# A change to a kernel

A Trainium2 kernel in raw Bass. Each change is traced through the code before it is run; then its result is given, and at the end why.

## The inputs

From the reference program:

~~~python
kernel_name = 'mk_adaln_d1_jaxref_r4_f4c4b8'
_drawn_inputs = setup_inputs
def setup_inputs(seed: int=0):
    np.random.seed(seed)
    _w = jnp.asarray
    def _L0_attn_setup():
        import jax, jax.numpy as jnp
        import numpy as np
        B, N, D_IN, D_OUT, H = (2, 512, 256, 256, 16)
        HEAD_DIM = D_OUT // H
        key = jax.random.key(seed)
        ks = jax.random.split(key, 8)
        s = 0.02
        return {'x': jax.random.normal(ks[0], (B, N, D_IN), dtype=jnp.float32), 'Wq': jax.random.normal(ks[1], (D_IN, D_OUT), dtype=jnp.float32) * s, 'Wk': jax.random.normal(ks[2], (D_IN, D_OUT), dtype=jnp.float32) * s, 'Wv': jax.random.normal(ks[3], (D_IN, D_OUT), dtype=jnp.float32) * s, 'Wo': jax.random.normal(ks[4], (D_OUT, D_OUT), dtype=jnp.float32) * s, 'bo': jnp.zeros((D_OUT,), dtype=jnp.float32), 'w': jax.random.uniform(ks[5], (H,), dtype=jnp.float32), 'v': jax.random.uniform(ks[6], (H,), dtype=jnp.float32)}
    _L0_attn_in = _L0_attn_setup()
    def _L0_ffn_setup():
        import jax, jax.numpy as jnp
        import numpy as np
        B, S, D = (4, 1024, 256)
        DD = 4 * D
        N_EXPERTS = 8
        CAPACITY = 1.0
        LN_EPS = 1e-05
        key = jax.random.key(seed)
        ks = jax.random.split(key, 8)
        s1 = 1.0 / np.sqrt(D)
        s2 = 1.0 / np.sqrt(DD)
        return {'x': jax.random.normal(ks[0], (B, S, D), jnp.float32), 'gate_w': jax.random.normal(ks[1], (N_EXPERTS, D), jnp.float32) * 0.02, 'ln_w': jnp.ones((D,), jnp.float32), 'ln_b': jnp.zeros((D,), jnp.float32), 'fc1s': jax.random.normal(ks[2], (N_EXPERTS, DD, D), jnp.float32) * s1, 'b1s': jax.random.normal(ks[3], (N_EXPERTS, DD), jnp.float32) * s1, 'fc2s': jax.random.normal(ks[4], (N_EXPERTS, D, DD), jnp.float32) * s2, 'b2s': jax.random.normal(ks[5], (N_EXPERTS, D), jnp.float32) * s2}
    _L0_ffn_in = _L0_ffn_setup()
    _L0_c = _w((lambda *s: np.random.randn(*s).astype(np.float32) * 0.05)(2, 256))
    _L0_wmod = _w((lambda *s: np.random.randn(*s).astype(np.float32) * 0.05)(256, 6 * 256) * 256 ** (-0.5))
    _d = {'L0_attn_x': _L0_attn_in['x'], 'L0_attn_Wq': _L0_attn_in['Wq'], 'L0_attn_Wk': _L0_attn_in['Wk'], 'L0_attn_Wv': _L0_attn_in['Wv'], 'L0_attn_Wo': _L0_attn_in['Wo'], 'L0_attn_bo': _L0_attn_in['bo'], 'L0_attn_w': _L0_attn_in['w'], 'L0_attn_v': _L0_attn_in['v'], 'L0_ffn_gate_w': _L0_ffn_in['gate_w'], 'L0_ffn_ln_w': _L0_ffn_in['ln_w'], 'L0_ffn_ln_b': _L0_ffn_in['ln_b'], 'L0_ffn_fc1s': _L0_ffn_in['fc1s'], 'L0_ffn_b1s': _L0_ffn_in['b1s'], 'L0_ffn_fc2s': _L0_ffn_in['fc2s'], 'L0_ffn_b2s': _L0_ffn_in['b2s'], 'L0_c': _L0_c, 'L0_wmod': _L0_wmod}
    _x0 = _d['L0_attn_x']
    _d['L0_attn_x'] = jax.random.normal(jax.random.fold_in(jax.random.key(seed), 1), (2, 2048, 256), dtype=_x0.dtype)
    del _x0
    return _d
def setup_inputs(seed=0):
    import zlib
    import numpy as np
    out = dict(_drawn_inputs(seed))
    spreads = {'L0_attn_bo': (0.0, 0.322), 'L0_ffn_ln_w': (1.0, 0.6), 'L0_ffn_ln_b': (0.0, 2.0)}
    factors = {'L0_attn_Wq': 8.0,
     'L0_attn_Wk': 8.0,
     'L0_attn_Wv': 8.0,
     'L0_attn_Wo': 8.0,
     'L0_attn_w': 8.0,
     'L0_attn_v': 8.0,
     'L0_ffn_b1s': 49.429,
     'L0_ffn_b2s': 64.0}
    for name, (base, spread) in spreads.items():
        noise = np.random.default_rng([zlib.crc32(name.encode()), seed]).standard_normal(out[name].shape)
        drawn = base * np.exp(spread * noise) if base else spread * noise
        out[name] = jnp.asarray(drawn.astype(out[name].dtype))
    for name, factor in factors.items():
        out[name] = (out[name] * factor).astype(out[name].dtype)
    return out
~~~

## The kernel

This version passes the check below. Parts that the changes do not touch are left out, as marked.

~~~python
from contextlib import ExitStack
import concourse.bass as bass
from concourse import mybir
F32 = mybir.dt.float32
BF16 = mybir.dt.bfloat16
I32 = mybir.dt.int32
U32 = mybir.dt.uint32
ALU = mybir.AluOpType
ACT = mybir.ActivationFunctionType
AX = mybir.AxisListType
P = 128
B, N, D = 2, 2048, 256
H = 16
HD = D // H
TOK = B * N
NT = TOK // P
BT = N // P
KC = D // P
E = 8
F = 4 * D
FC = F // P
CAP = TOK // E
EC = CAP // P
EPS = 1e-5
NW = D + E
# ... lines 26 to 35 left out
def adaln_block(nc, x, c_t, wmod, wq, wk, wv, wo, bo, dist_w, dist_v, gate_t, ln_w, ln_b,
                fc1_t, b1, fc2_t, b2, consts, out):
    ctx = ExitStack()
    with ctx:
        def sb(name, shape, dt=F32):
            return ctx.enter_context(nc.sbuf_tensor(name, shape, dt))
        def ps(name, shape, dt=F32):
            return ctx.enter_context(nc.psum_tensor(name, shape, dt))
# ... lines 44 to 48 left out
        normed = dram("normed", (TOK, NW), F32)
# ... lines 50 to 52 left out
        region_a = sb("region_a", [P, 8192])
# ... lines 54 to 69 left out
        tile_of = bconst[:, C_TILE:C_TILE + NT * E]
# ... lines 71 to 75 left out
        gate_sb = sb("gate_sb", [P, KC, E + 1])
        lnw_sb = sb("lnw_sb", [P, KC])
        lnb_sb = sb("lnb_sb", [P, KC])
        b1_sb = sb("b1_sb", [P, E, FC])
# ... lines 80 to 84 left out
        loaded = [ctx.enter_context(nc.semaphore("loaded0")), ctx.enter_context(nc.semaphore("loaded1"))]
        compacted = [ctx.enter_context(nc.semaphore("compacted0")), ctx.enter_context(nc.semaphore("compacted1"))]
        inverted = ctx.enter_context(nc.semaphore("inverted"))
        compact = sb("compact", [P, B, BT])
        spread = [ctx.enter_context(nc.semaphore("spread0")), ctx.enter_context(nc.semaphore("spread1"))]
        dumped = [ctx.enter_context(nc.semaphore("dumped0")), ctx.enter_context(nc.semaphore("dumped1"))]
        ld_heads = [ctx.enter_context(nc.semaphore(f"ld_heads{g}")) for g in range(NG)]
        ctx_normed = ctx.enter_context(nc.semaphore("ctx_normed"))
        biased = ctx.enter_context(nc.semaphore("biased"))
        ld_x2 = [ctx.enter_context(nc.semaphore(f"ld_x2_{i}")) for i in range(4)]
# ... lines 95 to 108 left out
        def load_inverse(sp, g, k):
            src = inverse[k * (H // KC):(k + 1) * (H // KC), g * GW:(g + 1) * GW]
            src = bass.AP(tensor=src.tensor, offset=src.offset, ap=[src.ap[0], [0, HD], src.ap[1]])
# ... lines 112 to 121 left out
        def add_bias(nc, pool, g):
# ... lines 123 to 125 left out
            nc.gpsimd.tensor_tensor(part, part, bo_gated[:, g // (NG // B), :].unsqueeze(1).to_broadcast([P, LN_GROUP, D]),
                                    ALU.add).then_inc(biased, 1)
        def dump(eng, pv_saved_sem, need, sums, h, j, quads, order):
            eng.wait_ge(pv_saved_sem, need)
            for q in quads:
                long, short = (j // 2 * BT + t[j % 2][q] for t in order)
                dst = heads_out[h, 0:HD + 1, long * P:(long + 1) * P]
                dst = bass.AP(tensor=dst.tensor, offset=dst.offset, ap=[dst.ap[0], [(short - long) * P, 2], dst.ap[1]])
                eng.dma_start(dst, sums[VW * q:VW * q + HD + 1, j % 2, :, :]).then_inc(dumped[j % 2], 16)
        def load_head(sp, h, b):
            t0 = b * N
            for first, s, copies in ((0, 0, 3), (3, 1, 3), (6, 2, 2)):
                src = q_split[s, bass.ds(h * HD, HD), t0:t0 + N]
                src = bass.AP(tensor=src.tensor, offset=src.offset, ap=[[0, copies], *src.ap])
                sp.dma_start(stacks[first * HD:(first + copies) * HD, b, 0, :], src).then_inc(loaded[b], 16)
            for first, count in ((0, 3), (3, 3), (6, 2)):
                src = k_split[0:count, bass.ds(h * HD, HD), t0:t0 + N]
                sp.dma_start(stacks[first * HD:(first + count) * HD, b, 1, :], src).then_inc(loaded[b], 16)
            src = factor_rows[bass.ds(h, 1), 0:N]
            sp.dma_start(factors[:, b, :], bass.AP(tensor=src.tensor, offset=src.offset, ap=[[1, P], [1, N]])).then_inc(loaded[b], 16)
        with ExitStack() as st, nc.Block() as block:
            sem = lambda name: st.enter_context(nc.semaphore(name))
            ld_x = [sem(f"ld_x{i}") for i in range(4)]
            vblock_set = sem("vblock_set")
            ld_c, ld_mod, ld_rows, ld_ident, ld_bo = sem("ld_c"), sem("ld_mod"), sem("ld_rows"), sem("ld_ident"), sem("ld_bo")
            ld_rest, ld_w, ld_dist = sem("ld_rest"), sem("ld_w"), sem("ld_dist")
            silu_exp, silu_done, modt_mm, modt_done = sem("silu_exp"), sem("silu_done"), sem("modt_mm"), sem("modt_done")
            bc_mm, gates_done = sem("bc_mm"), sem("gates_done")
            dist_iota, dist_exp, dist_done = sem("dist_iota"), sem("dist_exp"), sem("dist_done")
            dve_step, var_done, sqrt_done, xn_done = sem("dve_step"), sem("var_done"), sem("sqrt_done"), sem("xn_done")
            xt_mm, ht0_done, ht1_done = sem("xt_mm"), sem("ht0_done"), sem("ht1_done")
            proj_mm, part1, rest1, part2, part3 = sem("proj_mm"), sem("part1"), sem("rest1"), sem("part2"), sem("part3")
            val_mm, val_done, consts_done = sem("val_mm"), sem("val_done"), sem("consts_done")
            st_split, st_dist = [sem(f"st_split{i}") for i in range(4)], sem("st_dist")
            PB, SPLITS = 3, 4
            psum_xt = st.enter_context(nc.psum_tensor("psum_xt", [P, KC, GW], F32))
            psum_proj = st.enter_context(nc.psum_tensor("psum_proj", [P, PB, GW], F32))
            psum_rows = st.enter_context(nc.psum_tensor("psum_rows", [P, 2, D], F32))
            psum_val = st.enter_context(nc.psum_tensor("psum_val", [P, 2, 2, D], F32))
# ... lines 165 to 170 left out
            parts = [r[:, at:at + PW].bitcast(BF16).rearrange("p (s t) -> p s t", s=3)
                     for r, at in ((region_o, 768), (region_o, 768 + PW), (region_t, N), (region_t, N + PW))]
# ... lines 173 to 178 left out
            cs = st.enter_context(nc.sbuf_tensor("cs", [P, 4, KC, B], F32))
            dw_sb = st.enter_context(nc.sbuf_tensor("dw_sb", [P, 4], F32))
            bo_sb = st.enter_context(nc.sbuf_tensor("bo_sb", [P, D], F32))
            stats = st.enter_context(nc.sbuf_tensor("stats", [P, NT, 6], F32))
# ... lines 183 to 213 left out
            def _(pool):
# ... lines 215 to 222 left out
                pool.dma_start(gate_sb[:, :, 0:E], gate_t.rearrange("(k p) e -> p k e", p=P)).then_inc(ld_rest, 16)
                pool.dma_start(lnw_sb[:, :], ln_w).then_inc(ld_rest, 16)
                pool.dma_start(lnb_sb[:, :], ln_b).then_inc(ld_rest, 16)
                pool.dma_start(b1_sb[:, :, :], b1.rearrange("p (e f) -> p e f", e=E)).then_inc(ld_rest, 16)
# ... lines 227 to 232 left out
                nc.gpsimd.memset(gate_sb[:, :, E:E + 1], -1.0 / D)
# ... lines 234 to 249 left out
            def _(act):
# ... lines 251 to 253 left out
                for i, v in enumerate((dist_w, dist_v)):
                    act.dma_start(dw_sb[:, i:i + 1], bass.AP(tensor=v.tensor, offset=v.offset, ap=[[0, P // H], *v.ap])).then_inc(ld_dist, 16)
                act.dma_start(wmod_sb[:, :, 2 * D:], wmod_v[:, :, 2 * D:]).then_inc(ld_rows, 16)
                act.dma_start(bo_sb[:, :], bass.AP(tensor=bo.tensor, offset=bo.offset, ap=[[0, P], [1, D]])).then_inc(ld_bo, 16)
# ... lines 258 to 298 left out
            def _(dve):
# ... lines 300 to 304 left out
                def silu():
# ... lines 306 to 309 left out
                    dve.sem_inc(silu_done, 1)
# ... lines 311 to 337 left out
                def transposed(g):
# ... lines 339 to 341 left out
                    nc.vector.tensor_scalar(ht[:, 1, g * GW:(g + 1) * GW], psum_xt[:, 1, :],
                                            modt[:, 3, g // (NG // B):g // (NG // B) + 1],
                                            modt[:, 1, g // (NG // B):g // (NG // B) + 1], ALU.mult, ALU.add).then_inc(ht1_done, 1)
# ... lines 345 to 353 left out
                def factors():
                    dve.wait_ge(dist_exp, 2)
                    step(nc.vector.tensor_scalar(dw_sb[:, 2:3], dw_sb[:, 2:3], 1.0, 1.0 / HD ** 0.5, ALU.add, ALU.mult))
# ... lines 357 to 360 left out
                def gate_rows(n):
# ... lines 362 to 372 left out
                    step(nc.vector.scalar_tensor_tensor(dst, gtmp[:, 0, :], -1.0, gtmp[:, 1, :], ALU.add, ALU.mult))
# ... lines 374 to 463 left out
def attention(nc, o):
    region_x, region_a, region_o, region_p = (o[k] for k in ("region_x", "region_a", "region_o", "region_p"))
# ... lines 466 to 474 left out
    NR = ROUNDS * GROUPS
# ... lines 476 to 483 left out
    for region, counts in packing:
        starts = [sum(counts[:m]) * P for m in range(len(counts))]
        rows.update({nb - 1: region[:, at:at + nb * P] for nb, at in zip(counts, starts)})
# ... lines 487 to 496 left out
    SHIFT_BLOCKS, RELU_BLOCKS, RELU_GAP = 7, 5, 1.2
# ... lines 498 to 528 left out
    for b in range(B):
# ... lines 530 to 538 left out
        total, at = sum(cost for _, _, cost in items), 0.0
        for what, i, cost in items:
            begin, at = at, at + cost
            if what == "score":
                due[i], done[i] = (NR // B * (b + edge / total) - LEAD for edge in (begin, at))
# ... lines 544 to 573 left out
    relu_due, at = [0.0] * len(relu_parts), -NR
    for t, i in sorted((max(done[s] for s in slots_of[n] if slots[s][1] < hi) + 0.8, i) for i, (n, lo, hi) in enumerate(relu_parts)):
        at = relu_due[i] = max(t, at + RELU_GAP)
# ... lines 577 to 605 left out
    with ExitStack() as st, nc.Block() as block:
        sem = lambda name: st.enter_context(nc.semaphore(name))
        score_done, scaled = sem("score_done"), sem("scaled")
        shifted, relu_act, relu_pool, negated, shifted_pool, masked = (
            sem("shifted"), sem("relu_act"), sem("relu_pool"), sem("negated"), sem("shifted_pool"), sem("masked"))
        turned, exp_done, pv_done, pv_saved = sem("turned"), sem("exp_done"), sem("pv_done"), sem("pv_saved")
        values_done = [sem("values_done0"), sem("values_done1")]
        score_ps = st.enter_context(nc.psum_tensor("score_ps", [P, SB, SW], F32))
        turn_ps = st.enter_context(nc.psum_tensor("turn_ps", [P, TB, SW], F32))
        pv_ps = st.enter_context(nc.psum_tensor("pv_ps", [P, 4, P], F32))
        maxima = st.enter_context(nc.sbuf_tensor("maxima", [P, 5, NTL], F32))
# ... lines 617 to 620 left out
        def over_heads(emit):
            for _, what, j, h in order_of_all:
                emit(what, j, h)
        @block.sync
        def _(sp):
            load_head(sp, 0, 1)
            def emit(what, j, h):
                if what == "load" and h < H - 1:
                    sp.wait_ge(scaled, h * NS + (FREE_SCALED + last_of[j] + 1))
                    load_head(sp, h + 1, j)
                elif what == "dump":
                    quads = range(STREAMS // 2 if (h, j) == (H - 1, GROUPS - 1) else STREAMS)
                    dump(sp, pv_saved, h * GROUPS + (FREE_SAVED + j + 1), sums, h, j, quads, (firsts, seconds))
                elif what == "x2":
                    sp.wait_ge(values_done[j // 2], H)
                    load_x2(sp, x, j)
                elif what == "compact" and (h, j) != (H - 1, B - 1):
                    if h:
                        sp.wait_ge(spread[j], 16 * h)
                    gather_sums(sp, h, j)
                elif what == "spread" and (h, j) != (H - 1, B - 1):
                    spread_inverse(sp, h, j)
                    if (h, j) == (H // KC, 0):
                        for g in range(NG):
                            load_heads(sp, g, 0)
                    if (h, j) == (H - 1, 0):
                        sp.wait_ge(scaled, h * NS + (FREE_SCALED + last_of[0] + 1))
                        for g in range(NG // B):
                            load_heads(sp, g, 1)
                        sp.wait_ge(spread[j], 16 * H)
                        for g in range(NG // B):
                            for k in range(KC):
                                load_inverse(sp, g, k)
            over_heads(emit)
        @block.tensor
        def _(pe):
            pe.sem_inc(turned, FREE_TURNED)
            pe.sem_inc(pv_done, FREE_PV)
            def emit(what, j, h):
                if what == "score":
                    n, lo, hi = slots[j]
                    b, t = tiles[n]
                    if j == first_of[b]:
                        pe.wait_ge(loaded[b], h * LOADS + LOADS)
                    pe.wait_ge(scaled, h * NS + (FREE_SCALED + j - SB + 1))
                    nc.tensor.matmul(score_ps[:, j % SB, 0:(hi - lo) * P], stacks[:, b, 0, t * P:(t + 1) * P],
                                     stacks[:, b, 1, lo * P:hi * P], start=True, stop=True).then_inc(score_done, 1)
                elif what == "turn":
                    b = j // (NR // B)
                    if j % ROUNDS == 0:
                        pe.wait_ge(masked, h * NTL + max(masked_to[number[b, block_of(j, q)[0]]] for q in range(STREAMS)))
                    pe.wait_ge(exp_done, h * NR + (FREE_EXP + j + 1 - TB))
                    for q in range(STREAMS):
                        t, k, short = block_of(j, q)
                        if short and k == 0:
                            pe.wait_ge(masked, h * NTL + masked_to[number[b, t]])
                        last = nc.tensor.transpose(turn_ps[:, (h * NR + j) % TB, q * P:(q + 1) * P],
                                                   rows[t][:, k * P:(k + 1) * P], ident[:, :])
                    last.then_inc(turned, 1)
                elif what == "pv":
                    g = j // len(BATCHES)
                    b = g // 2
                    if j % len(BATCHES) == 0:
                        pe.wait_ge(pv_saved, h * GROUPS + (FREE_SAVED + g))
                        if g % 2 == 0:
                            pe.wait_ge(values_done[b], h + 1)
                    pe.wait_ge(exp_done, h * NR + (FREE_EXP + batch_end[j] + 1))
                    for r in range(NR):
                        if batch_of[r] == j:
                            for q in range(STREAMS):
                                t, k, short = block_of(r, q)
                                last = nc.tensor.matmul(pv_ps[VW * q:VW * (q + 1), short, :], vblock[:, b, k, :],
                                                        weight(r)[:, q * P:(q + 1) * P], start=(k == 0), stop=(k == t))
                    last.then_inc(pv_done, 1)
            over_heads(emit)
        @block.scalar
        def _(act):
            act.sem_inc(exp_done, FREE_EXP)
            act.sem_inc(pv_saved, FREE_SAVED)
            def emit(what, j, h):
                if what == "values":
                    act.wait_ge(pv_done, h * NBT + (FREE_PV - NBT + NBT // B * (j + 1)))
                    nc.scalar.copy(vblock[:, j, :, 0:HD], vals[:, j * BT:(j + 1) * BT, bass.ds(h * HD, HD)]).then_inc(values_done[j], 1)
                elif what == "turn":
                    act.wait_ge(turned, h * NR + (FREE_TURNED + j + 1))
                    if in_batch[j] == 0:
                        act.wait_ge(pv_done, h * NBT + (FREE_PV + batch_of[j] - 1))
                    nc.scalar.activation(weight(j), turn_ps[:, (h * NR + j) % TB, :], ACT.Exp).then_inc(exp_done, 1)
                elif what == "relu":
                    n, lo, hi = relu_parts[j]
                    act.wait_ge(scaled, h * NS + (FREE_SCALED + max(s for s in slots_of[n] if slots[s][1] < hi) + 1))
                    row = rows[tiles[n][1]][:, lo * P:hi * P]
                    nc.scalar.activation(row, row, ACT.Relu).then_inc(relu_act, 1)
                elif what == "save":
                    act.wait_ge(pv_done, h * NBT + (FREE_PV + len(BATCHES) * (j + 1)))
                    if h or j >= 2:
                        act.wait_ge(dumped[j % 2], DUMPED * (h * B + j // 2))
                    nc.scalar.copy(sums[:, j % 2, :, :], pv_ps[:, 0:2, ::-1]).then_inc(pv_saved, 1)
                    if (h, j) == (H - 1, GROUPS - 1):
                        dump(act, pv_saved, h * GROUPS + (FREE_SAVED + j + 1), sums, h, j, range(STREAMS // 2, STREAMS), (firsts, seconds))
            over_heads(emit)
        @block.vector
        def _(dve):
            dve.sem_inc(scaled, FREE_SCALED)
            def emit(what, j, h):
                if what == "score":
                    n, lo, hi = slots[j]
                    b, t = tiles[n]
                    if j == first_of[b]:
                        dve.wait_ge(loaded[b], h * LOADS + LOADS)
                    place = slots_of[n].index(j)
                    if place == 0:
                        dve.wait_ge(turned, h * NR + (FREE_TURNED + last_round(t) + 1 - (NR // B if b == 0 else 0)))
                    else:
                        dve.wait_ge(scaled, h * NS + (FREE_SCALED + slots_of[n][place - 1] + 1))
                    dve.wait_ge(score_done, h * NS + (j + 1))
                    u0 = N - P - t * P + lo * P
                    nc.vector.tensor_tensor_reduce(out=rows[t][:, lo * P:hi * P], in0=score_ps[:, j % SB, 0:(hi - lo) * P],
                                                   in1=factors[:, b, u0:u0 + (hi - lo) * P], scale=1.0,
                                                   scalar=maxima[:, place - 1, n:n + 1] if place else 0.0, op0=ALU.mult, op1=ALU.max,
                                                   accum_out=maxima[:, place, n:n + 1]).then_inc(scaled, 1)
                elif what == "invert" and (h, j) != (H - 1, B - 1):
                    dve.wait_ge(compacted[j], 16 * (h + 1))
                    nc.vector.reciprocal(compact[:, j, :], compact[:, j, :]).then_inc(inverted, 1)
                elif what == "shift":
                    n, lo, hi = shift_parts[j]
                    wait_top(dve, n, h)
                    row = rows[tiles[n][1]][:, lo * P:hi * P]
                    by_blocks = row.rearrange("p (k t) -> p k t", t=P)
                    nc.vector.tensor_scalar(row, by_blocks, 0.0, top(n), ALU.max, ALU.subtract).then_inc(shifted, 1)
            over_heads(emit)
# ... lines 752 to 754 left out
        def _(pool):
            def emit(what, n, h):
                if what == "negate":
                    wait_top(pool, n, h)
                    nc.gpsimd.tensor_scalar(maxima[:, 4, n:n + 1], top(n), -1.0, 0.0, ALU.mult, ALU.add).then_inc(negated, 1)
                elif what == "prelu":
                    row = rows[tiles[n][1]]
                    nc.gpsimd.tensor_scalar(row, row, LARGEST, 0.0, ALU.min, ALU.max).then_inc(relu_pool, 1)
                elif what == "pshift":
                    if n in prelus:
                        pool.wait_ge(relu_pool, h * len(prelus) + (prelus.index(n) + 1))
                    else:
                        pool.wait_ge(relu_act, h * len(relu_parts) + relu_to[n])
                    pool.wait_ge(negated, h * len(pools) + (pools.index(n) + 1))
                    row = rows[tiles[n][1]]
                    nc.gpsimd.tensor_scalar(row, row, maxima[:, 4, n:n + 1], 1.0, ALU.add, ALU.mult).then_inc(shifted_pool, 1)
                elif what == "mask":
                    if n in dshifts:
                        pool.wait_ge(shifted, h * len(shift_parts) + shifted_to[n])
                    else:
                        pool.wait_ge(shifted_pool, h * len(pools) + pshift_to[n])
                    t = tiles[n][1]
                    diagonal = rows[t][:, t * P:(t + 1) * P]
                    nc.gpsimd.affine_select(out=diagonal, in_=diagonal, pattern=[[-1, P]], compare_op=ALU.is_ge, fill=MASKED,
                                            base=P - 1, channel_multiplier=-1).then_inc(masked, 1)
            over_heads(emit)
            for g in range(NG // B):
                add_bias(nc, pool, g)
def mixture(nc, o):
    g_ = lambda *names: [o[k] for k in names]
    x, out, normed, fc1_t, fc2_t, b2 = g_("x", "out", "normed", "fc1_t", "fc2_t", "b2")
# ... lines 786 to 792 left out
    region_a, region_v, region_s, region_t, region_o, region_p, region_x = g_(
        "region_a", "region_v", "region_s", "region_t", "region_o", "region_p", "region_x")
# ... lines 795 to 797 left out
    COLS = NT * E
# ... lines 799 to 803 left out
    with ExitStack() as st, nc.Block() as block:
        sem = lambda name: st.enter_context(nc.semaphore(name))
        proj_done, x2_done, rstd1_done, z_done = sem("proj_done"), sem("x2_done"), sem("rstd1_done"), sem("z_done")
        gates_turned, gt_done, scaled_ident, eps_set = sem("gates_turned"), sem("gt_done"), sem("scaled_ident"), sem("eps_set")
        z_turned, h2t_done, gate_mm, gate_saved, gate_back, logits_done = (
            sem("z_turned"), sem("h2t_done"), sem("gate_mm"), sem("gate_saved"), sem("gate_back"), sem("logits_done"))
        h2_back, squared, std2_done, rstd2_done = sem("h2_back"), sem("squared"), sem("std2_done"), sem("rstd2_done")
        base_mm, base_done, normed_done = sem("base_mm"), sem("base_done"), sem("normed_done")
        st_out, st_normed, st_scores = sem("st_out"), sem("st_normed"), sem("st_scores")
        dve_step, cleared = sem("dve_step2"), sem("cleared2")
        centred, exped, scores_done, scores_turned = sem("centred"), sem("exped"), sem("scores_done"), sem("scores_turned")
        counted, totalled, places_done, places_turned = sem("counted"), sem("totalled"), sem("places_done"), sem("places_turned")
        onehot_done, tokens_mm, tokens_done, idx_spread, idx_done = (
            sem("onehot_done"), sem("tokens_mm"), sem("tokens_done"), sem("idx_spread"), sem("idx_done"))
        ld_weights, gathered = [sem("ld_weights0"), sem("ld_weights1")], [sem("gathered0"), sem("gathered1")]
        ld_bias2 = [sem("ld_bias2_0"), sem("ld_bias2_1")]
        idx_copied, y_turned, yt_done = sem("idx_copied"), sem("y_turned"), sem("yt_done")
        fc1_mm, gelu_done, fc2_mm, o_done, scattered = sem("fc1_mm"), sem("gelu_done"), sem("fc2_mm"), sem("o_done"), sem("scattered")
        sum_done, kept_done, gw_step, bits_set = sem("sum_done"), sem("kept_done"), sem("gw_step"), sem("bits_set")
        var_done, sqrt_done, inverse_step = sem("var1_done"), sem("sqrt1_done"), sem("inverse_step")
        passed_pool = sem("passed_pool2")
        high_done, row_copied = sem("high_done"), sem("row_copied")
        bank = [st.enter_context(nc.psum_tensor(f"bank{i}", [P, 512], F32)) for i in range(8)]
        zt_ps, gate_ps, small_ps = bank[2:4], bank[6], bank[7]
        proj_ps = [[bank[at + i][:, :].rearrange("p (t d) -> p t d", d=D) for i in range(2)] for at in (4, 0)]
        h2_ps = proj_ps
        base_ps = [bank[i][:, :].rearrange("p (t d) -> p t d", d=D) for i in (2, 3, 0, 1, 4)]
        PAIRS, PB = NT // 2, len(base_ps)
        found_ps = bank[5][:, 0:2 * P].rearrange("p (a x) -> p a x", a=E // QE)
        spread_ps = bank[5][:, 2 * P:3 * P].rearrange("p (q a r) -> p q a r", q=QE, a=E // QE)
# ... lines 834 to 842 left out
        gates_t = st.enter_context(nc.sbuf_tensor("gates_t", [P, B, 2, KC], F32))
        gated_ident = o["vblock"][:, 0, :, :].rearrange("p t w -> p (t w)").rearrange("p (b k c) -> p b k c", b=B, k=KC)
        spread_ident = o["vblock"][:, 1, :, :].rearrange("p t w -> p (t w)").rearrange("p (q j l) -> p q j l", q=QE, j=QE)
        tiny = st.enter_context(nc.sbuf_tensor("tiny", [P, 2], F32))
        gate_t_sb = region_t[:, 2560:2560 + 2 * P].rearrange("p (i t) -> p i t", i=2)
        scores = region_t[:, 3072:3072 + COLS].rearrange("p (h t e) -> p h t e", h=2, e=E)
# ... lines 849 to 852 left out
        found = st.enter_context(nc.sbuf_tensor("found", [P, 2 + 2 * TRIES], I32))
        threshold, digit_found = found[:, 0:1], found[:, 1:2]
        candidates, next_ones = found[:, 2:2 + TRIES], found[:, 2 + TRIES:2 + 2 * TRIES]
        bits = st.enter_context(nc.sbuf_tensor("bits", [P, DIGITS, TRIES], I32))
        count_b = st.enter_context(nc.sbuf_tensor("count_b", [P, 2 * TRIES + 4], BF16))
        count_f = st.enter_context(nc.sbuf_tensor("count_f", [P, 4], F32))
        high = region_t[:, 3584:3584 + COLS // 2].bitcast(BF16).rearrange("p (q c) -> p q c", q=P // LOW)
        low = region_t[:, 3712:3712 + COLS // 2].bitcast(BF16).rearrange("p (q c) -> p q c", q=P // LOW)
        tile_q = region_t[:, 3968:3968 + COLS // 2].bitcast(BF16).rearrange("p (q c) -> p q c", q=P // LOW)
        place_i = region_p[:, 0:3 * COLS].bitcast(I32).rearrange("p (i c) -> p i c", i=3)
        high_hot = region_t[:, 0:2048].bitcast(BF16).rearrange("p (r q c) -> p r q c", r=HIGH, q=P // LOW)
        low_hot = region_o[:, :].bitcast(BF16).rearrange("p (q r c) -> p q r c", r=LOW, q=P // LOW)
        token_of = region_s[:, :].bitcast(BF16).rearrange("p (s r q c) -> p s r q c", r=HIGH, s=2, q=P // LOW)
        row_f = st.enter_context(nc.sbuf_tensor("row_f", [P, 1], F32))
        warm = st.enter_context(nc.sbuf_tensor("warm", [P, 1], F32))
        idx_f = region_t[:, 3840:3840 + E * HIGH].rearrange("p (a q r) -> p a q r", q=QE, r=HIGH)
        powers = st.enter_context(nc.sbuf_tensor("powers", [P, DIGITS, TRIES], I32))
        idx_all = st.enter_context(nc.sbuf_tensor("idx_all", [P, E, EC], U32))
        idx_cur = st.enter_context(nc.sbuf_tensor("idx_cur", [P, 2, EC], U32))
        sides = st.enter_context(nc.sbuf_tensor("sides", [P, B, E, EC], F32))
        kept = st.enter_context(nc.sbuf_tensor("kept", [P, 2, B, EC], F32))
        w1_sb = [region_x[:, i * 4096:i * 4096 + 2048].rearrange("p (k f) -> p k f", k=KC) for i in range(2)]
        w2_sb = [region_x[:, i * 4096 + 2048:(i + 1) * 4096].rearrange("p (f d) -> p f d", d=D) for i in range(2)]
        hidden = region_a[:, 0:4096].rearrange("p (f t) -> p f t", f=FC)
        yt = region_a[:, 4096:6144].rearrange("p (i k t) -> p i k t", i=2, k=KC)
        o_sb = region_a[:, 6144:8192].rearrange("p (i c d) -> p i c d", i=2, c=EC)
        y_sb = region_c[:, 0:2 * EC * NW].rearrange("p (i c w) -> p i c w", i=2, c=EC)
        b2_sb = region_c[:, 4096:4096 + 2 * D].rearrange("p (i d) -> p i d", i=2)
        gw = region_c[:, 5120:5120 + EC * D].rearrange("p (c d) -> p c d", c=EC)
# ... lines 882 to 884 left out
        def over_experts(eng, emit):
            with eng.Fori(0, E // 2 - 1) as n:
                emit(2 * n, n, 0, True, True)
                emit(2 * n + 1, n, 1, True, True)
            emit(E - 2, E // 2 - 1, 0, True, False)
            emit(E - 1, E // 2 - 1, 1, False, False)
        def at(e, base=0):
            return bass.ds(e + base, 1) if not isinstance(e, int) else slice(e + base, e + base + 1)
        @block.sync
        def _(sp):
# ... lines 895 to 902 left out
            def load(e, i):
                src = fc1_t[at(e), :, :]
                sp.dma_start(w1_sb[i], src.rearrange("o (k p) f -> p (o k) f", p=P)).then_inc(ld_weights[i], 16)
                src = fc2_t[at(e), :, :]
                sp.dma_start(w2_sb[i], src.rearrange("o (f p) d -> p (o f) d", p=P)).then_inc(ld_weights[i], 16)
            def load_bias2(e, i):
                src = b2[at(e), :]
                sp.dma_start(b2_sb[:, i, :], bass.AP(tensor=src.tensor, offset=src.offset, ap=[[0, P], [1, D]])).then_inc(ld_bias2[i], 16)
# ... lines 911 to 913 left out
            for half in range(2):
                sp.dma_start(normed[:, D:NW].rearrange("(t h p) e -> h p t e", h=2, p=P)[half], scores[:, half, :, :]).then_inc(st_scores, 16)
            for g in range(G):
                t0, t1 = g * GT, (g + 1) * GT
                sp.wait_ge(normed_done, g + 1)
                sp.dma_start(normed[t0 * P:t1 * P, 0:D].rearrange("(t p) d -> p t d", p=P), nrm[:, t0:t1, :]).then_inc(st_normed, 16)
# ... lines 920 to 926 left out
            with sp.Fori(0, E // 2 - 1) as i:
                for j in range(2):
                    sp.wait_ge(sum_done, i * (2 * EC) + (2 + (j + 1) * EC))
                    load(2 * i + (2 + j), j)
                    load_bias2(2 * i + (2 + j), j)
            sp.wait_ge(scattered, 16 * EC * E)
        @block.tensor
        def _(pe):
            for s in range(G + 3):
# ... lines 936 to 964 left out
                if 0 <= s - 2 < G:
# ... lines 966 to 971 left out
                    for k in range(KC):
                        for i in range(GT):
                            last = nc.tensor.matmul(gate_ps[32 * i:32 * i + E + 1, 0:P], gate_sb[:, k, :],
# ... lines 975 to 1032 left out
            for a in range(E // QE):
                for t in range(NT):
                    c = t * (E // QE) + a
# ... lines 1036 to 1046 left out
            def turn(n, i):
                pe.wait_ge(gathered[i], n * (16 * EC) + 16 * EC)
                for k in range(KC):
                    for c in range(EC):
                        last = nc.tensor.transpose(y_ps[k][:, c * P:(c + 1) * P], y_sb[:, i, c, k * P:(k + 1) * P], ident[:, :])
                    last.then_inc(y_turned, 1)
            def emit(e, n, i, ahead, gathers):
                pe.wait_ge(ld_weights[i], n * 32 + 32)
                pe.wait_ge(yt_done, e * KC + KC)
                for f in range(FC):
                    pe.wait_ge(gelu_done, e * FC + (f + 1))
                    for k in range(KC):
                        last = nc.tensor.matmul(fc1_ps[f % 2][:, :], w1_sb[i][:, k, f * P:(f + 1) * P], yt[:, i, k, :],
                                                start=(k == 0), stop=(k == KC - 1))
                    last.then_inc(fc1_mm, 1)
                if ahead:
                    turn(n + i, 1 - i)
                for c in range(EC):
                    pe.wait_ge(sum_done, e * EC + (c + 1))
                    for f in range(FC):
                        if c == 0 and f >= FC - 2:
                            pe.wait_ge(gelu_done, e * FC + (f + 3))
                        last = nc.tensor.matmul(fc2_ps[c % 2][:, 0:D], hidden[:, f, c * P:(c + 1) * P], w2_sb[i][:, f, :],
                                                start=(f == 0), stop=(f == FC - 1))
                    last.then_inc(fc2_mm, 1)
            pe.wait_ge(base_done, PAIRS)
            turn(0, 0)
            over_experts(pe, emit)
        @block.scalar
        def _(act):
            act.sem_inc(gelu_done, 2)
# ... lines 1078 to 1129 left out
            nc.scalar.activation(warm[:, :], row_f[:, :], ACT.Gelu_apprx_tanh)
            def emit(e, n, i, ahead, gathers):
                for f in range(FC):
                    act.wait_ge(fc1_mm, e * FC + (f + 1))
                    nc.scalar.activation(hidden[:, f, :], fc1_ps[f % 2][:, :], ACT.Gelu_apprx_tanh,
                                         bias=b1_sb[:, at(e), f].rearrange("p o -> p o")).then_inc(gelu_done, 1)
            over_experts(act, emit)
        @block.vector
        def _(dve):
            dve.sem_inc(sum_done, 2)
            steps = [0]
            def step(ins):
                steps[0] += 1
                ins.then_inc(dve_step, 1)
                dve.wait_ge(dve_step, steps[0])
            nc.vector.memset(gate_ps[:, :], 0.0).then_inc(cleared, 1)
            dve.wait_ge(bits_set, 2)
            nc.vector.tensor_tensor(bits[:, :, :], bits[:, :, :], powers[:, :, :], ALU.logical_shift_left)
            def logits(g):
                dve.wait_ge(gate_back, g + 1)
                nc.vector.tensor_copy(neg_mean2[:, g * GT:(g + 1) * GT], small_ps[:, 0:P].rearrange("p (i r) -> p i r", i=GT)[:, :, E])
                nc.vector.tensor_copy(scores[:, :, 2 * g:2 * g + 2, :].rearrange("p h t e -> p t h e"),
                                      small_ps[:, 0:P].rearrange("p (t h r) -> p t h r", t=2, h=2)[:, :, :, 0:E]).then_inc(logits_done, 1)
            for s in range(G + 3):
# ... lines 1154 to 1159 left out
                if 0 <= s < G:
# ... lines 1161 to 1163 left out
                    for i in range(2):
                        dve.wait_ge(proj_done, 2 * g + i + 1)
                        pair = xs[:, t0 + 2 * i:t0 + 2 * i + 2, :]
                        nc.vector.tensor_tensor(pair, pair, proj_ps[g % 2][i], ALU.add).then_inc(x2_done, 1)
# ... lines 1168 to 1188 left out
            nc.vector.tensor_tensor(every, every, row_stat[:, 0, :].unsqueeze(2).to_broadcast([P, NT, E]), ALU.subtract).then_inc(centred, 1)
# ... lines 1190 to 1192 left out
            step(nc.vector.tensor_reduce(row_stat[:, 0, :], every, AX.X, ALU.add))
            step(nc.vector.reciprocal(row_stat[:, 1, :], row_stat[:, 0, :]))
            nc.vector.tensor_tensor(every, every, row_stat[:, 1, :].unsqueeze(2).to_broadcast([P, NT, E]), ALU.mult).then_inc(scores_done, 1)
# ... lines 1196 to 1206 left out
            for i in range(DIGITS):
                digit = DIGITS - 1 - i
                for c in range(TRIES):
                    at_c = tries(i).start + c
                    last = nc.vector.tensor_scalar((above, equal, run)[c], scores_t, candidates[:, c:c + 1].bitcast(F32), None, ALU.is_ge, ALU.add,
# ... lines 1212 to 1222 left out
                step(nc.vector.tensor_scalar(count_f[:, 0:TRIES], gate_ps[:, tries(i)], float(CAP), None, ALU.is_ge, ALU.add,
# ... lines 1224 to 1229 left out
            nc.vector.tensor_scalar(above, scores_t, threshold_f, None, ALU.is_gt, ALU.add, accum_out=count_b[:, ABOVE:ABOVE + 1]).then_inc(counted, 1)
            nc.vector.tensor_scalar(equal, scores_t, threshold_f, None, ALU.is_equal, ALU.add, accum_out=count_b[:, EQUAL:EQUAL + 1]).then_inc(counted, 1)
            dve.wait_ge(counted, DIGITS + 2)
            step(nc.vector.tensor_tensor_scan(run, equal, zeros, 0.0, ALU.add, ALU.add))
            dve.wait_ge(totalled, DIGITS + 2)
            step(nc.vector.tensor_scalar(count_f[:, 0:1], gate_ps[:, ABOVE:ABOVE + 1], -1.0, float(CAP), ALU.mult, ALU.add))
            step(nc.vector.tensor_tensor(count_f[:, 0:1], count_f[:, 0:1], gate_ps[:, EQUAL:EQUAL + 1], ALU.subtract))
            step(nc.vector.scalar_tensor_tensor(equal, run, count_f[:, 0:1], equal, ALU.is_le, ALU.mult))
            step(nc.vector.tensor_tensor(above, above, equal, ALU.add))
            nc.vector.tensor_scalar(trash, above, 1.0, None, ALU.mult, ALU.add, accum_out=count_b[:, CHOSEN:CHOSEN + 1]).then_inc(counted, 1)
            step(nc.vector.tensor_tensor_scan(run, above, zeros, 0.0, ALU.add, ALU.add))
            dve.wait_ge(totalled, DIGITS + 3)
            step(nc.vector.tensor_copy(count_f[:, 1:2], gate_ps[:, CHOSEN:CHOSEN + 1]))
            nc.vector.scalar_tensor_tensor(chosen, run, count_f[:, 1:2], above, ALU.add, ALU.mult).then_inc(places_done, 1)
            dve.wait_ge(places_turned, 1)
            step(nc.vector.tensor_scalar(place_i[:, 0, :], small_ps[:, 0:2 * P], float(LOW - 1), None, ALU.add))
# ... lines 1246 to 1259 left out
            def add_base(p):
                dve.wait_ge(base_mm, p + 1)
                pair = xs[:, 2 * p:2 * p + 2, :]
                nc.vector.tensor_tensor(pair, pair, base_ps[p % PB], ALU.add).then_inc(base_done, 1)
            for p in range(PB):
                add_base(p)
            dve.wait_ge(tokens_mm, E // QE)
            parts = found_ps[:, :, :].rearrange("p a (q s r) -> p a q s r", q=QE, s=2)
            step(nc.vector.tensor_scalar(idx_f, parts[:, :, :, 0, :], float(P), None, ALU.mult))
            nc.vector.tensor_tensor(idx_f, idx_f, parts[:, :, :, 1, :], ALU.add).then_inc(tokens_done, 1)
            dve.wait_ge(idx_spread, 1)
            for j in range(QE):
                mine = slice(j * LOW, (j + 1) * LOW)
                nc.vector.tensor_copy(idx_all[mine, :, :].rearrange("p (a q) c -> p q a c", q=QE),
                                      spread_ps[mine, :, :, j * EC:(j + 1) * EC]).then_inc(idx_done, 1)
            dve.wait_ge(idx_done, QE)
            nc.vector.tensor_scalar(sides[:, 0, :, :], idx_all[:, :, :], float(N), None, ALU.is_lt)
            step(nc.vector.tensor_scalar(sides[:, 1, :, :], idx_all[:, :, :], float(N), None, ALU.is_ge))
            for p in range(PB, PAIRS):
                add_base(p)
            def normed_in(e, i):
                for k in range(KC):
                    dve.wait_ge(y_turned, e * KC + (k + 1))
                    nc.vector.tensor_scalar(yt[:, i, k, :], y_ps[k][:, :], lnw_sb[:, k:k + 1], lnb_sb[:, k:k + 1],
                                            ALU.mult, ALU.add).then_inc(yt_done, 1)
            def emit(e, n, i, ahead, gathers):
                dve.wait_ge(gathered[i], n * (16 * EC) + 16 * EC)
                for b in range(B):
                    last = nc.vector.tensor_tensor(kept[:, i, b, :], y_sb[:, i, :, at(e, D)].rearrange("p c o -> p (c o)"),
                                                   sides[:, b, at(e), :].rearrange("p o c -> p (o c)"), ALU.mult)
                last.then_inc(kept_done, 1)
                dve.wait_ge(kept_done, e + 1)
                for c in range(EC):
                    last = nc.vector.tensor_scalar(gw[:, c, :], gates[:, 0, 2, :], kept[:, i, 0, c:c + 1], None, ALU.mult)
                last.then_inc(gw_step, 1)
                dve.wait_ge(gw_step, e * 2 + 1)
                for c in range(EC):
                    last = nc.vector.scalar_tensor_tensor(gw[:, c, :], gates[:, 1, 2, :], kept[:, i, 1, c:c + 1], gw[:, c, :], ALU.mult, ALU.add)
                last.then_inc(gw_step, 1)
                if ahead:
                    normed_in(e + 1, 1 - i)
                for c in range(EC):
                    dve.wait_ge(fc2_mm, e * EC + (c + 1))
                    if c == 0:
                        dve.wait_ge(ld_bias2[i], n * 16 + 16)
                    nc.vector.tensor_tensor(o_sb[:, i, c, :], fc2_ps[c % 2][:, 0:D], b2_sb[:, i, :], ALU.add).then_inc(sum_done, 1)
                    dve.wait_ge(sum_done, e * EC + (c + 3))
                    if c == 0:
                        dve.wait_ge(gw_step, e * 2 + 2)
                    nc.vector.tensor_tensor(o_sb[:, i, c, :], o_sb[:, i, c, :], gw[:, c, :], ALU.mult).then_inc(o_done, 1)
            normed_in(0, 0)
            over_experts(dve, emit)
        @block.gpsimd
        def _(pool):
            nc.gpsimd.iota(bits[:, :, :], [[0, DIGITS], [1, TRIES]], base=1, channel_multiplier=0).then_inc(bits_set, 1)
            nc.gpsimd.iota(powers[:, :, :], [[2, DIGITS], [0, TRIES]], base=0, channel_multiplier=0).then_inc(bits_set, 1)
            for g in range(GB, G):
                add_bias(nc, pool, g)
            nc.gpsimd.memset(tiny[:, 0:1], EPS).then_inc(eps_set, 1)
            for b in range(B):
                for k in range(KC):
                    nc.gpsimd.tensor_tensor(gated_ident[:, b, k, :], ident[:, :], gates[:, b, 2, k * P:(k + 1) * P], ALU.mult).then_inc(scaled_ident, 1)
# ... lines 1322 to 1355 stand in the diff
    import numpy as np
    from concourse.bass_utils import run_bass_kernel_spmd
    def a(v):
        return np.asarray(v)
    p = np.arange(P)
    consts = np.zeros((P, C_W), np.float32)
    consts[:, C_ID:C_ID + P] = np.eye(P)
    consts[:, C_FULL:C_FULL + P] = MASKED
    consts[:, C_SAME:C_SAME + P] = p[:, None] % E == p[None, :] % E
    consts[:, C_BELOW:C_BELOW + P] = (p[:, None] % E == p[None, :] % E) & (p[:, None] // E < p[None, :] // E)
    col = np.arange(NT * E)
    consts[:, C_TILE:C_TILE + NT * E] = (2 * (col // E % (NT // 2)) + col // (NT * E // 2))[None, :]
    consts[:, C_ROW:C_ROW + 1] = p[:, None]
    arrays = {
# ... lines 1370 to 1378 left out
        "b1": a(L0_ffn_b1s).reshape(E, FC, P).transpose(2, 0, 1).reshape(P, E * FC),
# ... lines 1380 to 1390 left out
~~~

## The check

Each version is built for the chip and then run in the instruction-level simulator with its race detector on. The run must end, and the outputs must be finite and agree with the reference within bounds. A version can fail by a data race, a semaphore race, a deadlock, NaN or inf, wrong values, a read of memory that it has not written, or a refusal by the build. The simulator fills memory that was never written with NaN and refuses most reads of bytes that still belong to an earlier tile.

## Change 1, to the kernel above

~~~diff
--- before.py
+++ after.py
@@ -1322,34 +1322,29 @@
             for q in range(QE):
                 nc.gpsimd.tensor_copy(spread_ident[:, q, :, :],
                                       ident[:, q * LOW:(q + 1) * LOW].unsqueeze(1).to_broadcast([P, QE, LOW])).then_inc(scaled_ident, 1)
-            def gather(e, i):
-                nc.gpsimd.tensor_copy(idx_cur[:, i, :], idx_all[:, at(e), :].rearrange("p o c -> p (o c)")).then_inc(idx_copied, 1)
-                pool.wait_ge(idx_copied, e + 1)
-                pool.sem_inc(passed_pool, 1)
+            def gather(e):
+                i, n = e % 2, e // 2
+                if e >= 2:
+                    pool.wait_ge(y_turned, KC * (e - 1))
+                    pool.wait_ge(kept_done, e - 1)
                 for c in range(EC):
                     nc.gpsimd.indirect_dma_start(y_sb[:, i, c, :], None, normed,
-                                                 bass.IndirectOffsetOnAxis(ap=idx_cur[:, i, c:c + 1], axis=0)).then_inc(gathered[i], 16)
-            def emit(e, n, i, ahead, gathers):
-                for c in range(EC):
-                    pool.wait_ge(o_done, e * EC + (c + 1))
-                    pool.sem_inc(passed_pool, 1)
-                    nc.gpsimd.indirect_dma_start(out, bass.IndirectOffsetOnAxis(ap=idx_cur[:, i, c:c + 1], axis=0),
-                                                 o_sb[:, i, c, :], None, compute_op=ALU.add).then_inc(scattered, 16)
-                pool.wait_ge(scattered, e * (16 * EC) + 16 * EC)
-                pool.sem_inc(passed_pool, 1)
-                if gathers:
-                    gather(e + 2, i)
+                                                 bass.IndirectOffsetOnAxis(ap=idx_all[:, e, c:c + 1], axis=0)).then_inc(gathered[i], 16)
             pool.wait_ge(st_normed, 16 * G)
             pool.wait_ge(st_scores, 32)
             pool.wait_ge(idx_done, QE)
-            pool.sem_inc(passed_pool, 1)
-            for c in range(EC):
-                nc.gpsimd.indirect_dma_start(y_sb[:, 0, c, :], None, normed,
-                                             bass.IndirectOffsetOnAxis(ap=idx_all[:, 0, c:c + 1], axis=0)).then_inc(gathered[0], 16)
-            nc.gpsimd.tensor_copy(idx_cur[:, 0, :], idx_all[:, 0, :]).then_inc(idx_copied, 1)
-            gather(1, 1)
+            gather(0)
+            gather(1)
             pool.wait_ge(st_out, 16 * G)
-            over_experts(pool, emit)
+            for e in range(E):
+                if e + 2 < E:
+                    gather(e + 2)
+                if e:
+                    pool.wait_ge(scattered, e * (16 * EC))
+                for c in range(EC):
+                    pool.wait_ge(o_done, e * EC + (c + 1))
+                    nc.gpsimd.indirect_dma_start(out, bass.IndirectOffsetOnAxis(ap=idx_all[:, e, c:c + 1], axis=0),
+                                                 o_sb[:, e % 2, c, :], None, compute_op=ALU.add).then_inc(scattered, 16)
 def kernel(L0_attn_x, L0_attn_Wq, L0_attn_Wk, L0_attn_Wv, L0_attn_Wo, L0_attn_bo, L0_attn_w, L0_attn_v,
            L0_ffn_gate_w, L0_ffn_ln_w, L0_ffn_ln_b, L0_ffn_fc1s, L0_ffn_b1s, L0_ffn_fc2s, L0_ffn_b2s, L0_c, L0_wmod):
     import concourse.bacc as bacc
~~~

### Trace

1. The diff, hunk by hunk.
 - `gather(e, i)` becomes `gather(e)`. It drops the `idx_cur` copy, its `idx_copied` wait and a `passed_pool` increment, and adds waits on `y_turned` and `kept_done` for e >= 2. Offsets now come from `idx_all[:, e, c:c + 1]`.
 - `emit` goes. With it go `pool.wait_ge(scattered, e * (16 * EC) + 16 * EC)` ahead of `gather(e + 2, i)`, and two more `passed_pool` increments.
 - The prologue issues `gather(0)` and `gather(1)`, without copies.
 - The runtime loop becomes a Python loop over e. Trip e does gather e+2, a wait for the scatters up to e-1, then the four scatters of e.
 - Buffers touched: `y_sb`, `o_sb`, `idx_all`, `out`. Semaphores: `gathered`, `scattered`, `o_done`, `y_turned`, `kept_done`.

2. Constants: TOK = 4096, CAP = 512, EC = 4, KC = 2, E = 8. One expert adds 64 to `gathered[i]`, 64 to `scattered`, 4 to `o_done`, 2 to `y_turned` and 1 to `kept_done`.

3. Offsets. Is `idx_all[:, e, c:c + 1]` a legal [P, 1] U32 offset, written in time? The old prologue used the same form for expert 0. The vector engine writes all of `idx_all` in QE copies, each `.then_inc(idx_done, 1)`, and the pool keeps `pool.wait_ge(idx_done, QE)` ahead of `gather(0)`. No later printed line writes `idx_all`. The only printed uses of `idx_cur` were the removed ones, so it is left unread. This closes.

4. Removed increments. Does anything wait on `passed_pool` or `idx_copied`? No printed line does. The complete `emit` bodies of tensor, scalar and vector do not name them. Lines 882 to 884 and the left-out parts of the blocks are not visible, so nothing is concluded from them.

5. Reuse of `y_sb`. Trip 0 runs gather(2) into slot 0, with `y_turned >= 2` and `kept_done >= 1`. The readers of slot 0 for expert 0 are `turn(0, 0)`, whose last transposes raise `y_turned` to 2, and the `kept` products, where `last.then_inc(kept_done, 1)` marks the second of two vector instructions in a FIFO. Trip 3 runs gather(5): `y_turned >= 8` means turns 0 to 3, and `kept_done >= 4` means experts 0 to 3. Trip 5 runs gather(7): 12 and 6, covering expert 5. The slot is free each time.

6. Could `gathered[i]` be raised past a wait still pending? The waiters for expert e are `turn` and the vector `emit`. Both have passed their waits before `y_turned` and `kept_done` reach the values that gather(e+2) needs. In `gather` at least, there is no semaphore race.

7. Deadlock. Trip 1 needs `y_turned >= 4` and `kept_done >= 2`. turn(1) sits in PE emit(0) and needs only gather(1); the second `kept` is at the start of vector emit(1), after emit(0). Trip 5 needs `kept_done >= 6`, at the start of vector emit(5), which waits for gather(5) from trip 3. No vector or tensor wait names `scattered`, and the pool's own waits on it ask only for scatters issued in earlier trips, so no cycle closes through it.

8. `out` accumulation. Two experts may choose the same token, so their adds must not overlap. Trip e waits `scattered >= 64*e`, exactly the whole count of all earlier experts, before its first scatter. Within one expert the four scatters carry distinct tokens, as before. `st_out` is still waited for before any scatter. The adds are ordered.

9. Reuse of `o_sb`. The removed wait on `scattered` also held back gather(e+2), so its removal matters beyond `out`. In the old code vector emit(e+2) could not pass `dve.wait_ge(gathered[i], n * (16 * EC) + 16 * EC)` until scatter(e) had completed, which freed `o_sb[:, i]`. What orders this now? Gather(e+2) stands before scatter(e) in the same trip, so its completion says nothing about scatter(e).

10. A middle trip, vector emit(4), writing slot 0 last read by scatter(2). Before its `o_sb` writes it runs `normed_in(5, 1)`, which needs `y_turned` 12 and so gather(5). Gather(5) is issued in trip 3, after scatter(2) was issued, but the pool had then waited only for `scattered >= 128`, experts 0 and 1. Scatter(2) is issued but no semaphore shows it complete. The Trainium skill's DMA page says that on one queue of one engine a later descriptor's completion implies that an earlier one has finished reading. That may protect the source read here; whether the checker credits it is unclear. This case is therefore not decisive.

11. The last trip, vector emit(7), called as `emit(E - 1, E // 2 - 1, 1, False, False)`. With `ahead` False there is no `normed_in(8)`. It writes `o_sb[:, 1, c, :]`, last read by scatter(5).
 - Its waits: `gathered[1] >= 256` (gather(7), issued in trip 5 before any scatter(5)), `kept_done`, `gw_step`, `fc2_mm`, `ld_bias2[1]`, `sum_done`.
 - `fc2_mm` leads to PE, which waits on `ld_weights`, `yt_done`, `gelu_done` and `sum_done`. The weight and bias loads on sync wait on `sum_done`. The scalar engine waits on `fc1_mm`. None leads to scatter(5).
 - The pool in trip 5 waits `scattered >= 320` and then `o_done >= 21` to 24 before issuing. `o_done` is raised by the vector engine, which does not stop for the pool to issue scatter(5).
 So the write `nc.vector.tensor_tensor(o_sb[:, i, c, :], fc2_ps[c % 2][:, 0:D], b2_sb[:, i, :], ALU.add)` for expert 7 has no path from scatter(5)'s read, nor even from its issue. The same-queue argument of step 10 does not apply, because gather(7) comes earlier on the queue.

12. Could timing hide it? Vector emit(6) and the matmuls of expert 7 lie between, so scatter(5) has probably finished and the values may be right. An unordered pair is still what a race detector reports. `pool.wait_ge(scattered, 384)` in trip 6 orders only the pool's own scatter(6), and its increments gate no vector instruction.

13. Weighing: `y_sb`, `idx_all`, `out` and the waits close. The write-after-read hazard on `o_sb` slot 1 between scatter(5) and expert 7 is open on every schedule, and experts 2 to 6 rest at best on queue behaviour. The forecast is a data race on `o_sb`; wrong values would follow only if the scatters lagged far behind.

Verdict before the run: it fails with a data race (chance of passing: 7 in 100).

### Result

The version failed with a data race.

~~~text
RaceCondition: Single-core race (core 0)
WRITE(region_a) without proper synchronization with prior op READ(region_a) that updates scattered to 336, but this WRITE only waited on scattered >= 320. The prior op is SDMA packets on SWDGE queue 0 (qPoolDynamic) engines 0,1,2,3,4,5,6,7,8,9,10,11,12,13,14,15 (#59 on engine 0).
Prior Instruction I-29736 :  PL DMACopy out=[dt.float32@result_set:[[256, 4096], [1, 256]]] in=[dt.float32@region_a_set+7168:[[8192, 128], [1, 256]], dt.uint32@idx_all_set+20:[[32, 128], [1, 1]], R[Pool_last_index_29734]] queue=qPoolDynamic mode=Copy oob_is_err=True cce_op=AluOpType.add single_packet=False ant_dge_precooked=False  update:S[scattered]+=16
Current Instruction I-29501 : DVE TensorTensor wait:S[ld_bias2_1]>=64 out=[dt.float32@region_a_set+7168:[[8192, 128], [1, 256]]] in=[dt.float32@bank4_set:[[512, 128], [1, 256]], dt.float32@region_c_set+4352:[[8192, 128], [1, 256]]] op=AluOpType.add  update:S[sum_done]++1
~~~

## Trying a fix

Step 11 found it. `idx_all_set+20` is expert 5, chunk 0; the read at `region_a_set+7168` is `o_sb[:, 1, 0, :]`. `ld_bias2_1` >= 64 makes the write expert 7's. Only 320 of the needed 336, or 384 for all four chunks, is covered; the vector engine needs its own wait.

~~~diff
--- before.py
+++ after.py
@@ -1303,4 +1303,5 @@
                     if c == 0:
                         dve.wait_ge(ld_bias2[i], n * 16 + 16)
+                        dve.wait_ge(scattered, e * (16 * EC))
                     nc.vector.tensor_tensor(o_sb[:, i, c, :], fc2_ps[c % 2][:, 0:D], b2_sb[:, i, :], ALU.add).then_inc(sum_done, 1)
                     dve.wait_ge(sum_done, e * EC + (c + 3))
~~~

Before its first `o_sb` write, expert e now waits for every scatter through e-1, which includes e-2 on its slot. Scatter(e) needs `o_done` raised after this wait, so no uncounted increment races it. Scatter(e-1) needs only `y_turned`, `kept_done` and `o_done` from experts up to e-1, so no cycle closes. Early gathers stay. The remaining risks are the runtime wait for zero at e = 0 and a hidden second race; both look small. Chance of passing: 88 in 100.

The patched version passed the check.

The run confirms that the wait orders the pair; nothing ran on a chip. Awaiting full completion cures the fault but over-orders: slot reuse needs scatters through e-2, at 64·(e-1). It gives up overlapping expert e's `o_sb` writes with scatter(e-1). "needed 336" is false: four scatters share `scattered`, so only 384 is proof. "needs its own wait" is false: a pool wait before gather(e+2) also works, if scatter(e) is again issued ahead of that wait; in the changed order such a wait would never end. Scatter(e-1) "needs only" omits `scattered` and `st_out`.

## Why change 1 failed

The deciding rule is the Trainium skill's DMA page: a completion semaphore orders a transfer once its full increment has arrived, and here the vector engine had waited for neither scatter(5)'s nor that of a DMA queued behind it. Before the change, the pool waited for `scattered` at 384 ahead of gather(7), and expert 7 waited for that gather. A chip has no other order here, so a late scatter could add expert 7's rows at expert 5's tokens (not run).

The trace in hindsight. The forecast was right. Step 11 decided it: it named the reported pair and the gather that stands before the scatter. Step 9 had found the removed protection. Step 10 left open whether queue order is credited. The message's 320 likely shows that it is: gather(7) sits behind scatter(4), which ends at 5·64 = 320. On the same reasoning expert 4 is covered through gather(5), queued behind scatter(2), and the named pair lies where that cover ends. Step 4 noted the left-out lines and concluded nothing from them; step 12's "probably finished" is a guess on timing. No second fault showed in the patched version.

To carry over. When a gather is moved ahead of a scatter and the scatter's completion wait is removed, check each buffer that wait freed indirectly, here `o_sb` as well as `y_sb`. Trace the last trip separately, since it lacks the look-ahead that covers the middle trips.
